# Starting credits on the DMA and pick semaphores of the raw-Bass deformable-convolution pipeline, with every matching wait shifted

A Trainium2 kernel in raw Bass, reviewed for correctness before it was run.

## The reference

~~~python
import numpy as np
import jax
import jax.numpy as jnp
def _softmax(x, axis=-1):
    return jax.nn.softmax(x, axis=axis)
def _gelu(x):
    return jax.nn.gelu(x, approximate=True)
def _silu(x):
    return jax.nn.silu(x)
def _sigmoid(x):
    return jax.nn.sigmoid(x)
def _layernorm(x, axis=-1, eps=1e-5):
    m = jnp.mean(x, axis=axis, keepdims=True)
    v = jnp.var(x, axis=axis, keepdims=True)
    return (x - m) / jnp.sqrt(v + eps)
def _scatter_add(tgt, idx, src, axis=0):
    return tgt.at[idx].add(src)
def _segment_sum(src, seg, n):
    return jax.ops.segment_sum(src, seg, n)
kernel_name = 'mk_conv_preact_d1_conv_nchw32_f48b06'
def setup_inputs(seed: int = 0):
    np.random.seed(seed)
    _w = jnp.asarray
    def _rec_inputs():
        import jax
        import jax.numpy as jnp
        _gk = jax.random.key(seed)
        x = -9.26e-05 + 0.9999 * jax.random.normal(jax.random.fold_in(_gk, 1), (8, 32, 384, 384), jnp.float32)
        return x
    x = _rec_inputs()
    def _L0_conv_setup():
        import jax, jax.numpy as jnp
        import numpy as np
        B, C, H, W = (8, 32, 384, 384)
        PLANES, K, P, D, OFFSET = (32, 3, 1, 1, 1)
        def conv2d(x, w, b, pad, dil=1):
            out = jax.lax.conv_general_dilated(x, w, window_strides=(1, 1), padding=[(pad, pad), (pad, pad)], rhs_dilation=(dil, dil), dimension_numbers=('NCHW', 'OIHW', 'NCHW'))
            return out + b[None, :, None, None]
        def reflect(t, rng):
            two = 2.0 * rng
            m = jnp.mod(jnp.abs(t), two)
            r = jnp.where(m > rng, two - m, m)
            return jnp.clip(r, 0.0, rng)
        key = jax.random.key(seed)
        k1, k2, k3 = jax.random.split(key, 3)
        x = jax.random.normal(k1, (B, C, H, W), dtype=jnp.float32)
        koff = 2 * OFFSET + 1
        w_off = jax.random.normal(k2, (2 * C, C, koff, koff), dtype=jnp.float32) * (1.0 / np.sqrt(C * koff * koff))
        b_off = jnp.zeros((2 * C,), dtype=jnp.float32)
        w_dcn = jax.random.normal(k3, (PLANES, C, K, K), dtype=jnp.float32) * (1.0 / np.sqrt(C * K * K))
        b_dcn = jnp.zeros((PLANES,), dtype=jnp.float32)
        return {'x': x, 'w_off': w_off, 'b_off': b_off, 'w_dcn': w_dcn, 'b_dcn': b_dcn}
    _L0_conv_all = _L0_conv_setup()
    _L0_conv_in = {k: v for k, v in _L0_conv_all.items() if k in ('w_off', 'b_off', 'w_dcn', 'b_dcn', )}
    del _L0_conv_all
    return {
        "x": x,
        "L0_conv_w_off": _L0_conv_in["w_off"],
        "L0_conv_b_off": _L0_conv_in["b_off"],
        "L0_conv_w_dcn": _L0_conv_in["w_dcn"],
        "L0_conv_b_dcn": _L0_conv_in["b_dcn"],
    }
def reference(x, L0_conv_w_off, L0_conv_b_off, L0_conv_w_dcn, L0_conv_b_dcn):
    import jax
    import jax.numpy as jnp
    def _L0_conv_ref(x, w_off, b_off, w_dcn, b_dcn):
        import jax, jax.numpy as jnp
        import numpy as np
        B, C, H, W = (8, 32, 384, 384)
        PLANES, K, P, D, OFFSET = (32, 3, 1, 1, 1)
        def conv2d(x, w, b, pad, dil=1):
            out = jax.lax.conv_general_dilated(x, w, window_strides=(1, 1), padding=[(pad, pad), (pad, pad)], rhs_dilation=(dil, dil), dimension_numbers=('NCHW', 'OIHW', 'NCHW'))
            return out + b[None, :, None, None]
        def reflect(t, rng):
            two = 2.0 * rng
            m = jnp.mod(jnp.abs(t), two)
            r = jnp.where(m > rng, two - m, m)
            return jnp.clip(r, 0.0, rng)
        b, c, h, w = x.shape
        n = b * c
        off = (jax.nn.sigmoid(conv2d(x, w_off, b_off, OFFSET * D, D)) - 0.5) * (2.0 * OFFSET)
        off = off.reshape(n, 2, h, w)
        offx = off[:, 0] / (w - 1)
        offy = off[:, 1] / (h - 1)
        gy_base = jnp.arange(h, dtype=jnp.float32) / (h - 1) * 2.0 - 1.0
        gx_base = jnp.arange(w, dtype=jnp.float32) / (w - 1) * 2.0 - 1.0
        gx = gx_base[None, None, :] - offx
        gy = gy_base[None, :, None] - offy
        ix = reflect((gx + 1.0) * 0.5 * (w - 1), float(w - 1))
        iy = reflect((gy + 1.0) * 0.5 * (h - 1), float(h - 1))
        ix0 = jnp.floor(ix)
        iy0 = jnp.floor(iy)
        wx = ix - ix0
        wy = iy - iy0
        i0 = jnp.clip(ix0, 0, w - 1).astype(jnp.int32)
        i1 = jnp.clip(ix0 + 1, 0, w - 1).astype(jnp.int32)
        j0 = jnp.clip(iy0, 0, h - 1).astype(jnp.int32)
        j1 = jnp.clip(iy0 + 1, 0, h - 1).astype(jnp.int32)
        planes = x.reshape(n, h, w)
        nidx = jnp.arange(n)[:, None, None]
        v00 = planes[nidx, j0, i0]
        v01 = planes[nidx, j0, i1]
        v10 = planes[nidx, j1, i0]
        v11 = planes[nidx, j1, i1]
        sampled = v00 * (1 - wy) * (1 - wx) + v01 * (1 - wy) * wx + v10 * wy * (1 - wx) + v11 * wy * wx
        out = sampled.reshape(b, c, h, w)
        return conv2d(out, w_dcn, b_dcn, P, D)
    def _gn(v, G=16, eps=1e-5):
        B_, C_, H_, W_ = v.shape
        g = v.reshape(B_, G, C_ // G, H_, W_)
        m = jnp.mean(g, axis=(2, 3, 4), keepdims=True)
        s = jnp.var(g, axis=(2, 3, 4), keepdims=True)
        return ((g - m) / jnp.sqrt(s + eps)).reshape(v.shape)
    def _ln_c(v, eps=1e-6):
        m = jnp.mean(v, axis=1, keepdims=True)
        s = jnp.var(v, axis=1, keepdims=True)
        return (v - m) / jnp.sqrt(s + eps)
    def _ln_t(v, eps=1e-5):
        m = jnp.mean(v, axis=-1, keepdims=True)
        s = jnp.var(v, axis=-1, keepdims=True)
        return (v - m) / jnp.sqrt(s + eps)
    def _to_tokens(v):
        B_, C_, H_, W_ = v.shape
        return v.reshape(B_, C_, H_ * W_).transpose(0, 2, 1)
    def _from_tokens(t, like):
        B_, C_, H_, W_ = like.shape
        return t.transpose(0, 2, 1).reshape(B_, C_, H_, W_)
    x = x + _L0_conv_ref(_gn(x), L0_conv_w_off, L0_conv_b_off, L0_conv_w_dcn, L0_conv_b_dcn)
    return x
_drawn_inputs = setup_inputs
def setup_inputs(seed=0):
    import zlib
    import numpy as np
    out = dict(_drawn_inputs(seed))
    spreads = {'L0_conv_b_off': (0.0, 0.268), 'L0_conv_b_dcn': (0.0, 0.1)}
    factors = {}
    for name, (base, spread) in spreads.items():
        noise = np.random.default_rng([zlib.crc32(name.encode()), seed]).standard_normal(out[name].shape)
        drawn = base * np.exp(spread * noise) if base else spread * noise
        out[name] = jnp.asarray(drawn.astype(out[name].dtype))
    for name, factor in factors.items():
        out[name] = (out[name] * factor).astype(out[name].dtype)
    return out
~~~

## The kernel before

This version passed the check below.

~~~python
from contextlib import ExitStack
import concourse.bass as bass
from concourse import mybir
B, C, H, W = 8, 32, 384, 384
KW = 3
GROUP = 2
EPS = 1e-5
QR = 4
P = QR * C
G = 2
SR = G * QR
STEPS = H // SR
U = 6
ITERS = STEPS // U
WP = W + 2
HALF = P // 2
NX, NR, NN, NT, NU, NO = 6, 2, 3, 2, 2, 2
CREDIT = 6
BANDS = P // C
SPAN = H * W // BANDS
CH = 512
NCH = SPAN // CH
CPI = NCH // ITERS
PER_STEP = [0, 2, 2, 2, 2, 1]
assert sum(PER_STEP) == CPI and len(PER_STEP) == U and STEPS % U == 0 and NCH % ITERS == 0
OX, OY, OUTC = 0, 1, 2
CONSTS = 2 * KW + QR + 2
INNER, TOP, BOTTOM = 0, 1, 2
def conv_kernel(nc, x, w_all, bias_all, avg_src, avg_dst, out):
    f32 = mybir.dt.float32
    u32 = mybir.dt.uint32
    ALU = mybir.AluOpType
    ACT = mybir.ActivationFunctionType
    def rows(t, b, row0, step=QR):
        v = t[bass.ds(b, 1), :, :, :].rearrange("b c h w -> (b c) h w")
        return v[:, bass.ds(row0, G, step) if step != 1 else bass.ds(row0, G), :]
    xs = x.rearrange("b c (q r) w -> b (c q) (r w)", q=BANDS)
    ctx = ExitStack()
    with ctx:
        def sb(name, shape, dt=f32):
            return ctx.enter_context(nc.sbuf_tensor(name, shape, dt))
        def ps(name, shape):
            return ctx.enter_context(nc.psum_tensor(name, shape, f32))
        def sem(name):
            return ctx.enter_context(nc.semaphore(name))
        x0 = sb("x0", [P, NX, G, W])
        xn = sb("xn", [P, NR, 2, G, W])
        CENTRE, UP, MID, DOWN = 0, 1, 2, 3
        norm = sb("norm", [P, NN, 4, G, WP])
        near = sb("near", [P, NT, 3, G, WP])
        shift = sb("shift", [P, NT, 2, G, WP])
        pick = sb("pick", [P, NT, 2, G, WP])
        samp = sb("samp", [P, NU, G, WP])
        samp_up = sb("samp_up", [P, NU, G, WP])
        samp_dn = sb("samp_dn", [P, NU, G, WP])
        res = sb("res", [P, NO, G, W])
        stat_in = sb("stat_in", [P, 2, CPI * CH])
        stats = sb("stats", [P, NCH, 6])
        mv = sb("mv", [P, 2])
        dev = sb("dev", [P, 4])
        gvar = sb("gvar", [P, 1])
        minus_half = sb("minus_half", [P, 1])
        coef = sb("coef", [P, 2])
        wt = sb("wt", [P, 3, 3, KW, HALF])
        bias = sb("bias", [P, 3])
        a_src = sb("a_src", [P, P])
        a_dst = sb("a_dst", [P, P])
        p_off = [ps(f"p_off{k}", [P, G, 512]) for k in range(2)]
        p_out = ps("p_out", [P, G, 512])
        p_stat = ps("p_stat", [P, 512])
        consts_in = sem("consts_in")
        zeroed = sem("zeroed")
        weights_seq = sem("weights_seq")
        var_ready = sem("var_ready")
        root_done = sem("root_done")
        weights_ready = sem("weights_ready")
        pads_ready = sem("pads_ready")
        rows_in = [sem("rows_in_even"), sem("rows_in_odd")]
        moved = [sem("moved_even"), sem("moved_odd")]
        dn_last = [sem("dn_last_even"), sem("dn_last_odd")]
        stored = [sem("stored_even"), sem("stored_odd")]
        stat_got = [sem("stat_got_0"), sem("stat_got_1")]
        stat_seq = sem("stat_seq")
        stat_agg = sem("stat_agg")
        mean_mm = sem("mean_mm")
        dev_seq = sem("dev_seq")
        group_mm = sem("group_mm")
        coef_ready = sem("coef_ready")
        norm_done = sem("norm_done")
        near_pre = sem("near_pre")
        off_mm = [sem("xoff_mm"), sem("yoff_mm")]
        tanh_done = [sem("xtanh_done"), sem("ytanh_done")]
        size_done = [sem("xsize_done"), sem("ysize_done")]
        pick_done = [sem("xpick_done"), sem("ypick_done")]
        v_near = sem("v_near")
        v_centre = sem("v_centre")
        v_corner = sem("v_corner")
        v_xdiff = sem("v_xdiff")
        v_xprod = sem("v_xprod")
        v_xlerp = sem("v_xlerp")
        v_ydiff = sem("v_ydiff")
        v_yprod = sem("v_yprod")
        samp_done = sem("samp_done")
        out_mm = sem("out_mm")
        out_done = sem("out_done")
        held = {"sp": sem("sp_held"), "dve": sem("dve_held")}
        def hold(eng, name, semaphore, value):
            eng.wait_ge(semaphore, value)
            eng.sem_inc(held[name], 1)
        block = ctx.enter_context(nc.Block())
        ROWS_IN, MOVED, LAST, STORED = 3 * QR * 16, 5 * 16, 16, QR * 16
        def uses(b, i, u):
            return b * (STEPS // 2) + i * (U // 2) + u // 2 + 1
        def image(eng, step):
            with eng.Fori(0, B) as b:
                for u in range(U):
                    step(b, 0, u, u if u < 2 else None, u)
                with eng.Fori(1, ITERS - 1) as i:
                    for u in range(U):
                        step(b, i, i * U + u, None, u)
                for u in range(U):
                    s = STEPS - U + u
                    step(b, ITERS - 1, s, s if s >= STEPS - 2 else None, u)
        @block.sync
        def _(sp):
            sp.wait_ge(zeroed, 4)
            for ro in range(2):
                for ky in range(KW):
                    kr = ro + ky
                    sp.dma_start(
                        wt[kr * C:(kr + 1) * C, INNER, :, :, ro * C:(ro + 1) * C].rearrange("k u d m -> k (u d) m"),
                        w_all[ky].rearrange("u d k m -> k (u d) m")).then_inc(consts_in, 16)
            for r in range(QR):
                sp.dma_start(bias[r * C:(r + 1) * C, :], bias_all).then_inc(consts_in, 16)
            sp.dma_start(a_src[:, :], avg_src).then_inc(consts_in, 16)
            sp.dma_start(a_dst[:, :], avg_dst).then_inc(consts_in, 16)
            def load(b, row0, slot_x, slot_n, first, last):
                for r in range(QR):
                    sp.dma_start(x0[r * C:(r + 1) * C, slot_x], rows(x, b, row0 + r)).then_inc(rows_in[slot_n], 16)
                for r in range(QR):
                    src = rows(x, b, 1, QR - 2) if first and r == 0 else rows(x, b, row0 + r - 1)
                    sp.dma_start(xn[r * C:(r + 1) * C, slot_n, 0], src).then_inc(rows_in[slot_n], 16)
                for r in range(QR):
                    src = rows(x, b, H - QR, QR - 2) if last and r == QR - 1 else rows(x, b, row0 + r + 1)
                    sp.dma_start(xn[r * C:(r + 1) * C, slot_n, 1], src).then_inc(rows_in[slot_n], 16)
            for i in range(ITERS):
                if i >= 2:
                    sp.wait_ge(stat_seq, (i - 1) * CPI)
                sp.dma_start(stat_in[:, i % 2, :], xs[0, :, i * CPI * CH:(i + 1) * CPI * CH]).then_inc(stat_got[i % 2], 16)
            load(0, 0, 0, 0, True, False)
            load(0, SR, 1, 1, False, False)
            def step(b, i, m, s, u):
                n = b * STEPS + m
                nxt = (b + 1) % B
                if u == 0:
                    hold(sp, "sp", stat_seq, (b + 1) * NCH + i * CPI)
                    sp.dma_start(stat_in[:, 0, :],
                                 xs[bass.ds(nxt, 1), :, bass.ds(i * (CPI * CH), CPI * CH)].rearrange("b p f -> (b p) f")
                                 ).then_inc(stat_got[0], 16)
                hold(sp, "sp", out_done, n - 3 + CREDIT)
                hold(sp, "sp", norm_done, n + 1)
                edge = s is not None and s >= STEPS - 2
                bb, row = (nxt, (s + 2 - STEPS) * SR) if edge else (b, (m + 2) * SR)
                load(bb, row, (u + 2) % NX, u % NR, edge and row == 0,
                     isinstance(m, int) and m + 2 == STEPS - 1)
                hold(sp, "sp", samp_done, n + 1 + CREDIT)
                hold(sp, "sp", out_mm, n - 1 + CREDIT)
                a, z = u % NU, (u - 1) % NU
                sp.dma_start(samp_up[C:P, a], samp[0:P - C, a]).then_inc(moved[a], 16)
                sp.dma_start(samp_up[0:C, a, 1:G], samp[P - C:P, a, 0:G - 1]).then_inc(moved[a], 16)
                above = samp[P - C:P, a, G - 1] if s == 0 else samp[P - C:P, z, G - 1]
                if s == 0:
                    above = samp[0:C, a, 0]
                sp.dma_start(samp_up[0:C, a, 0], above).then_inc(moved[a], 16)
                sp.dma_start(samp_dn[0:P - C, a], samp[C:P, a]).then_inc(moved[a], 16)
                sp.dma_start(samp_dn[P - C:P, a, 0:G - 1], samp[0:C, a, 1:G]).then_inc(moved[a], 16)
                if s != 0:
                    sp.dma_start(samp_dn[P - C:P, z, G - 1], samp[0:C, a, 0]).then_inc(dn_last[z], 16)
                if s == STEPS - 1:
                    sp.dma_start(samp_dn[P - C:P, a, G - 1], samp[0:C, a, 0]).then_inc(dn_last[a], 16)
                def store(n, row0, u):
                    hold(sp, "sp", out_done, n + 1 + CREDIT)
                    for r in range(QR):
                        sp.dma_start(rows(out, b, row0 + r), res[r * C:(r + 1) * C, u % NO]).then_inc(stored[u % NO], 16)
                if s not in (0, 1):
                    store(n - 2, (m - 2) * SR, u)
                if s == STEPS - 1:
                    store(n - 1, (STEPS - 2) * SR, u - 1)
                    store(n, (STEPS - 1) * SR, u)
            image(sp, step)
            for k in range(2):
                sp.wait_ge(stored[k], B * STEPS // 2 * STORED)
                sp.wait_ge(rows_in[k], (B * STEPS // 2 + 1) * ROWS_IN)
        @block.gpsimd
        def _(pool):
            for t in (norm, near, shift):
                nc.gpsimd.memset(t[:], 0.0).then_inc(pads_ready, 1)
            nc.gpsimd.memset(pick[:], 1.0).then_inc(pads_ready, 1)
            nc.gpsimd.memset(minus_half[:], -0.5).then_inc(pads_ready, 1)
            pool.wait_ge(pads_ready, 5)
            def root(images):
                pool.wait_ge(var_ready, images)
                nc.gpsimd.tensor_tensor(coef[:, 0:1], gvar[:, :], minus_half[:, :], ALU.pow).then_inc(root_done, 1)
            root(1)
            with pool.Fori(0, B) as b:
                root(b + 2)
        @block.scalar
        def _(act):
            act.wait_ge(pads_ready, 5)
            act.wait_ge(weights_ready, 2)
            def normalise(b, i, u):
                n, a = b * STEPS + i * U + u, u % NN
                act.wait_ge(rows_in[u % NR], uses(b, i, u) * ROWS_IN)
                act.wait_ge(samp_done, n - 2 + CREDIT)
                act.wait_ge(off_mm[1], n - 2 + CREDIT)
                nc.scalar.activation(norm[:, a, MID, :, 1:W + 1], x0[:, u % NX], ACT.Identity,
                                     bias=coef[:, 1:2], scale=coef[:, 0:1])
                for k, plane in ((0, UP), (1, DOWN)):
                    last = nc.scalar.activation(norm[:, a, plane, :, 1:W + 1], xn[:, u % NR, k], ACT.Identity,
                                                bias=coef[:, 1:2], scale=coef[:, 0:1])
                last.then_inc(norm_done, 1)
            def lay_out(n, u):
                a, t = u % NN, u % NT
                act.wait_ge(norm_done, n + 1)
                act.wait_ge(samp_done, n - 1 + CREDIT)
                for k, plane in enumerate((UP, MID, DOWN)):
                    nc.scalar.activation(near[:, t, k, :, 2:W + 1], norm[:, a, plane, :, 1:W], ACT.Copy)
                nc.scalar.activation(norm[:, a, CENTRE, :, 1:W + 1], norm[:, a, UP, :, 1:W + 1],
                                     ACT.Copy).then_inc(near_pre, 1)
            act.wait_ge(coef_ready, 1)
            normalise(0, 0, 0)
            lay_out(0, 0)
            def step(b, i, m, s, u):
                n = b * STEPS + m
                t = u % NT
                act.wait_ge(samp_done, n - 1 + CREDIT)
                for k in range(2):
                    lo = 1 if k == 0 else 0
                    act.wait_ge(off_mm[k], n + 1 + CREDIT)
                    nc.scalar.activation(shift[:, t, k, :, 1:W + 1], p_off[k][:, :, 0:W], ACT.Tanh,
                                         bias=bias[:, k:k + 1], scale=-0.5).then_inc(tanh_done[k], 1)
                    nc.scalar.activation(pick[:, t, k, :, 1 + lo:W + 1], p_off[k][:, :, lo:W], ACT.Relu,
                                         bias=bias[:, k:k + 1], scale=-0.5).then_inc(pick_done[k], 1)
                    act.wait_ge(tanh_done[k], n + 1)
                    nc.scalar.activation(shift[:, t, k, :, 1:W + 1], shift[:, t, k, :, 1:W + 1], ACT.Abs,
                                         scale=0.5).then_inc(size_done[k], 1)
                if s == STEPS - 1:
                    act.wait_ge(coef_ready, b + 2)
                normalise(b, i, u + 1)
                lay_out(n + 1, u + 1)
            image(act, step)
        @block.tensor
        def _(pe):
            pe.wait_ge(consts_in, 16 * CONSTS)
            pe.sem_inc(off_mm[0], CREDIT)
            pe.sem_inc(off_mm[1], CREDIT)
            pe.sem_inc(out_mm, CREDIT)
            def group_mean():
                nc.tensor.matmul(p_stat[:, 0:1], a_src[:, :], mv[:, 0:1], start=True, stop=True).then_inc(mean_mm, 1)
            def group_both():
                nc.tensor.matmul(p_stat[:, 2:4], a_dst[:, :], dev[:, 2:4], start=True, stop=True).then_inc(group_mm, 1)
            pe.wait_ge(stat_agg, 1)
            group_mean()
            pe.wait_ge(dev_seq, 3)
            group_both()
            pe.wait_ge(weights_ready, 2)
            def conv(dst, conv_no, above, below, first, last):
                for g in range(G):
                    for dx in range(KW):
                        for half, src in ((0, above), (1, below)):
                            v = TOP if first and g == 0 and half == 0 else \
                                BOTTOM if last and g == G - 1 and half == 1 else INNER
                            mm = nc.tensor.matmul(dst[half * HALF:(half + 1) * HALF, g, 0:W], wt[:, v, conv_no, dx, :],
                                                  src[:, g, dx:dx + W], start=(dx == 0), stop=(dx == KW - 1))
                return mm
            def offsets(n, u, first, last):
                a = u % NN
                pe.wait_ge(norm_done, n + 1)
                for k in range(2):
                    pe.wait_ge(pick_done[k], n)
                    conv(p_off[k], k, norm[:, a, UP], norm[:, a, DOWN], first, last).then_inc(off_mm[k], 1)
            def output(b, i, u, first, last):
                n, a = b * STEPS + i * U + u, u % NU
                pe.wait_ge(moved[a], uses(b, i, u) * MOVED)
                pe.wait_ge(dn_last[a], uses(b, i, u) * LAST)
                pe.wait_ge(out_done, n + CREDIT)
                conv(p_out, OUTC, samp_up[:, a], samp_dn[:, a], first, last).then_inc(out_mm, 1)
            def step(b, i, m, s, u):
                n = b * STEPS + m
                offsets(n, u, s == 0, s == STEPS - 1)
                if s == STEPS - 1:
                    pe.wait_ge(stat_agg, b + 2)
                    group_mean()
                if s not in (0, 1):
                    first_out = isinstance(m, int) and m == 2
                    output(b, i, u - 2, first_out, False)
                if s == STEPS - 1:
                    pe.wait_ge(dev_seq, (b + 2) * 3)
                    group_both()
                    output(b, i, u - 1, False, False)
                    output(b, i, u, False, True)
            image(pe, step)
        @block.vector
        def _(dve):
            nc.vector.memset(wt[:], 0.0).then_inc(zeroed, 1)
            nc.vector.memset(samp_up[:], 0.0).then_inc(zeroed, 1)
            nc.vector.memset(samp_dn[:], 0.0).then_inc(zeroed, 1)
            nc.vector.memset(samp[:], 0.0).then_inc(zeroed, 1)
            dve.wait_ge(consts_in, 16 * CONSTS)
            nc.vector.tensor_scalar(bias[:, 0:2], bias[:, 0:2], -0.5, None, ALU.mult).then_inc(weights_seq, 1)
            dve.wait_ge(weights_seq, 1)
            nc.vector.tensor_copy(wt[:, TOP], wt[:, INNER]).then_inc(weights_seq, 1)
            nc.vector.tensor_copy(wt[:, BOTTOM], wt[:, INNER]).then_inc(weights_seq, 1)
            dve.wait_ge(weights_seq, 3)
            nc.vector.memset(wt[0:C, TOP], 0.0).then_inc(weights_ready, 1)
            nc.vector.memset(wt[P - C:P, BOTTOM], 0.0).then_inc(weights_ready, 1)
            def bn(k, src):
                nc.vector.bn_stats(stats[:, k, :], src).then_inc(stat_seq, 1)
            def partition_stats(images):
                hold(dve, "dve", stat_seq, images * NCH)
                nc.vector.bn_aggr(mv[:, :], stats[:, :, :].rearrange("p k s -> p (k s)")).then_inc(stat_agg, 1)
            def deviation(images):
                dve.wait_ge(stat_agg, images)
                dve.wait_ge(mean_mm, images)
                nc.vector.tensor_tensor(dev[:, 0:1], mv[:, 0:1], p_stat[:, 0:1], ALU.subtract).then_inc(dev_seq, 1)
                nc.vector.tensor_copy(dev[:, 2:3], mv[:, 0:1]).then_inc(dev_seq, 1)
                dve.wait_ge(dev_seq, images * 3 - 1)
                nc.vector.scalar_tensor_tensor(dev[:, 3:4], dev[:, 0:1], dev[:, 0:1], mv[:, 1:2],
                                               ALU.mult, ALU.add).then_inc(dev_seq, 1)
            def coefficients(images, normalised):
                dve.wait_ge(group_mm, images)
                if normalised is not None:
                    dve.wait_ge(norm_done, normalised)
                nc.vector.tensor_scalar(gvar[:, :], p_stat[:, 3:4], EPS, None, ALU.add).then_inc(var_ready, 1)
                dve.wait_ge(root_done, images)
                nc.vector.scalar_tensor_tensor(coef[:, 1:2], p_stat[:, 2:3], -1.0, coef[:, 0:1],
                                               ALU.mult, ALU.mult).then_inc(coef_ready, 1)
            for k in range(NCH):
                if k % CPI == 0:
                    dve.wait_ge(stat_got[k // CPI % 2], (k // CPI // 2 + 1) * 16)
                bn(k, stat_in[:, k // CPI % 2, k % CPI * CH:(k % CPI + 1) * CH])
            partition_stats(1)
            deviation(1)
            coefficients(1, None)
            dve.sem_inc(samp_done, CREDIT)
            dve.sem_inc(out_done, CREDIT)
            def sample(b, i, u, first):
                n = b * STEPS + i * U + u
                a, t, z = u % NN, u % NT, u % NU
                hold(dve, "dve", near_pre, n + 1)
                hold(dve, "dve", pick_done[0], n + 1)
                for k, plane in enumerate((UP, MID, DOWN)):
                    pk = nc.vector.copy_predicated(near[:, t, k, :, 1:W], pick[:, t, 0, :, 1:W].bitcast(u32),
                                                   norm[:, a, plane, :, 2:W + 1])
                pk.then_inc(v_near, 1)
                hold(dve, "dve", pick_done[1], n + 1)
                nc.vector.copy_predicated(norm[:, a, CENTRE, :, 1:W + 1], pick[:, t, 1, :, 1:W + 1].bitcast(u32),
                                          norm[:, a, DOWN, :, 1:W + 1]).then_inc(v_centre, 1)
                hold(dve, "dve", v_near, n + 1)
                nc.vector.copy_predicated(near[:, t, 0, :, 1:W + 1], pick[:, t, 1, :, 1:W + 1].bitcast(u32),
                                          near[:, t, 2, :, 1:W + 1]).then_inc(v_corner, 1)
                base = norm[:, a, CENTRE:MID + 1:MID - CENTRE, :, :].rearrange("p k g w -> p k (g w)")
                pair = near[:, t, 0:2, :, :].rearrange("p k g w -> p k (g w)")
                tx = shift[:, t, 0:1].rearrange("p k g w -> p k (g w)").broadcast_to([P, 2, G * WP])
                ty = shift[:, t, 1].rearrange("p g w -> p (g w)")
                dve.wait_ge(v_corner, n + 1)
                dve.wait_ge(v_centre, n + 1)
                nc.vector.tensor_tensor(pair, pair, base, ALU.subtract).then_inc(v_xdiff, 1)
                dve.wait_ge(v_xdiff, n + 1)
                dve.wait_ge(size_done[0], n + 1)
                nc.vector.tensor_tensor(pair, tx, pair, ALU.mult).then_inc(v_xprod, 1)
                dve.wait_ge(v_xprod, n + 1)
                nc.vector.tensor_tensor(pair, base, pair, ALU.add).then_inc(v_xlerp, 1)
                chosen, middle = (near[:, t, k].rearrange("p g w -> p (g w)") for k in range(2))
                dve.wait_ge(v_xlerp, n + 1)
                nc.vector.tensor_tensor(chosen, chosen, middle, ALU.subtract).then_inc(v_ydiff, 1)
                dve.wait_ge(v_ydiff, n + 1)
                dve.wait_ge(size_done[1], n + 1)
                nc.vector.tensor_tensor(chosen, ty, chosen, ALU.mult).then_inc(v_yprod, 1)
                dve.wait_ge(v_yprod, n + 1)
                dve.wait_ge(moved[z], uses(b, i, u - 2) * MOVED)
                dve.wait_ge(moved[1 - z], uses(b, i, u - 1) * MOVED)
                if not first:
                    dve.wait_ge(dn_last[1 - z], uses(b, i, u - 3) * LAST)
                nc.vector.tensor_tensor(samp[:, z].rearrange("p g w -> p (g w)"), middle, chosen, ALU.add).then_inc(samp_done, 1)
            def result(b, i, u):
                n = b * STEPS + i * U + u
                dve.wait_ge(out_mm, n + 1 + CREDIT)
                dve.wait_ge(stored[u % NO], uses(b, i, u - 2) * STORED)
                nc.vector.scalar_tensor_tensor(res[:, u % NO], p_out[:, :, 0:W], bias[:, 2:3], x0[:, u % NX],
                                               ALU.add, ALU.add).then_inc(out_done, 1)
            def step(b, i, m, s, u):
                n = b * STEPS + m
                def some_stats():
                    first = sum(PER_STEP[:u])
                    for k in range(first, first + PER_STEP[u]):
                        if k == first:
                            dve.wait_ge(stat_got[0], (ITERS // 2 + b * ITERS + i + 1) * 16)
                        bn_at(i, k)
                def bn_at(i, k):
                    dst = stats[:, bass.ds(i * CPI + k, 1), :].rearrange("p k s -> p (k s)")
                    nc.vector.bn_stats(dst, stat_in[:, 0, k * CH:(k + 1) * CH]).then_inc(stat_seq, 1)
                if s == STEPS - 1:
                    some_stats()
                    partition_stats(b + 2)
                sample(b, i, u, s == 0)
                if s == STEPS - 1:
                    deviation(b + 2)
                else:
                    some_stats()
                if s not in (0, 1):
                    result(b, i, u - 2)
                if s == STEPS - 1:
                    coefficients(b + 2, (b + 1) * STEPS)
                    result(b, i, u - 1)
                    result(b, i, u)
            image(dve, step)
def kernel(x, L0_conv_w_off, L0_conv_b_off, L0_conv_w_dcn, L0_conv_b_dcn):
    import numpy as np
    import concourse.bacc as bacc
    from concourse.bass_utils import run_bass_kernel_spmd
    x, w_off, b_off, w_dcn, b_dcn = (np.ascontiguousarray(a) for a in (
        x, L0_conv_w_off, L0_conv_b_off, L0_conv_w_dcn, L0_conv_b_dcn))
    w_all = np.stack([w_off[0::2], w_off[1::2], w_dcn])
    w_all = np.ascontiguousarray(w_all.transpose(3, 0, 4, 2, 1))
    bias_all = np.ascontiguousarray(np.stack([b_off[0::2], b_off[1::2], b_dcn], axis=1))
    source = np.arange(P) // BANDS // GROUP
    target = np.arange(P) % C // GROUP
    share = np.float32(1 / (GROUP * BANDS))
    avg_src = np.where(source[:, None] == source[None, :], share, np.float32(0))
    avg_dst = np.where(source[:, None] == target[None, :], share, np.float32(0))
    nc = bacc.Bacc("TRN2", target_bir_lowering=False, num_devices=1)
    arrays = {"x": x, "w_all": w_all, "bias_all": bias_all, "avg_src": avg_src, "avg_dst": avg_dst}
    args = [nc.dram_tensor(f"in_{k}", a.shape, mybir.dt.from_np(a.dtype), kind="ExternalInput").ap()
            for k, a in arrays.items()]
    out = nc.dram_tensor("out", x.shape, mybir.dt.float32, kind="ExternalOutput").ap()
    conv_kernel(nc, *args, out)
    r = run_bass_kernel_spmd(nc, [{f"in_{k}": a for k, a in arrays.items()}], core_ids=[0])
    return r.results[0]["out"]
~~~

## The change

The pipeline reuses its buffers in rotation, and the first trips wait on uses that never happened. Four semaphore families (`moved`, `dn_last`, `stored`, `pick_done`) still let those trips through with a wait of zero. The change gives each of them an opening credit of one full use, or `CREDIT` for `pick_done`, as `off_mm`, `out_mm`, `samp_done` and `out_done` already have. Every wait on them rises by the same amount, so each one asks for a positive count and the schedule stays the same.

~~~diff
--- before.py
+++ after.py
@@ -186,11 +186,15 @@
                     store(n - 2, (m - 2) * SR, u)
                 if s == STEPS - 1:
                     store(n - 1, (STEPS - 2) * SR, u - 1)
                     store(n, (STEPS - 1) * SR, u)
+            for k in range(2):
+                sp.sem_inc(moved[k], MOVED)
+                sp.sem_inc(dn_last[k], LAST)
+                sp.sem_inc(stored[k], STORED)
             image(sp, step)
             for k in range(2):
-                sp.wait_ge(stored[k], B * STEPS // 2 * STORED)
+                sp.wait_ge(stored[k], (B * STEPS // 2 + 1) * STORED)
                 sp.wait_ge(rows_in[k], (B * STEPS // 2 + 1) * ROWS_IN)
         @block.gpsimd
         def _(pool):
             for t in (norm, near, shift):
@@ -226,8 +230,10 @@
                 for k, plane in enumerate((UP, MID, DOWN)):
                     nc.scalar.activation(near[:, t, k, :, 2:W + 1], norm[:, a, plane, :, 1:W], ACT.Copy)
                 nc.scalar.activation(norm[:, a, CENTRE, :, 1:W + 1], norm[:, a, UP, :, 1:W + 1],
                                      ACT.Copy).then_inc(near_pre, 1)
+            act.sem_inc(pick_done[0], CREDIT)
+            act.sem_inc(pick_done[1], CREDIT)
             act.wait_ge(coef_ready, 1)
             normalise(0, 0, 0)
             lay_out(0, 0)
             def step(b, i, m, s, u):
@@ -276,14 +282,14 @@
             def offsets(n, u, first, last):
                 a = u % NN
                 pe.wait_ge(norm_done, n + 1)
                 for k in range(2):
-                    pe.wait_ge(pick_done[k], n)
+                    pe.wait_ge(pick_done[k], n + CREDIT)
                     conv(p_off[k], k, norm[:, a, UP], norm[:, a, DOWN], first, last).then_inc(off_mm[k], 1)
             def output(b, i, u, first, last):
                 n, a = b * STEPS + i * U + u, u % NU
-                pe.wait_ge(moved[a], uses(b, i, u) * MOVED)
-                pe.wait_ge(dn_last[a], uses(b, i, u) * LAST)
+                pe.wait_ge(moved[a], (uses(b, i, u) + 1) * MOVED)
+                pe.wait_ge(dn_last[a], (uses(b, i, u) + 1) * LAST)
                 pe.wait_ge(out_done, n + CREDIT)
                 conv(p_out, OUTC, samp_up[:, a], samp_dn[:, a], first, last).then_inc(out_mm, 1)
             def step(b, i, m, s, u):
                 n = b * STEPS + m
@@ -347,14 +353,14 @@
             def sample(b, i, u, first):
                 n = b * STEPS + i * U + u
                 a, t, z = u % NN, u % NT, u % NU
                 hold(dve, "dve", near_pre, n + 1)
-                hold(dve, "dve", pick_done[0], n + 1)
+                hold(dve, "dve", pick_done[0], n + 1 + CREDIT)
                 for k, plane in enumerate((UP, MID, DOWN)):
                     pk = nc.vector.copy_predicated(near[:, t, k, :, 1:W], pick[:, t, 0, :, 1:W].bitcast(u32),
                                                    norm[:, a, plane, :, 2:W + 1])
                 pk.then_inc(v_near, 1)
-                hold(dve, "dve", pick_done[1], n + 1)
+                hold(dve, "dve", pick_done[1], n + 1 + CREDIT)
                 nc.vector.copy_predicated(norm[:, a, CENTRE, :, 1:W + 1], pick[:, t, 1, :, 1:W + 1].bitcast(u32),
                                           norm[:, a, DOWN, :, 1:W + 1]).then_inc(v_centre, 1)
                 hold(dve, "dve", v_near, n + 1)
                 nc.vector.copy_predicated(near[:, t, 0, :, 1:W + 1], pick[:, t, 1, :, 1:W + 1].bitcast(u32),
@@ -377,17 +383,17 @@
                 dve.wait_ge(v_ydiff, n + 1)
                 dve.wait_ge(size_done[1], n + 1)
                 nc.vector.tensor_tensor(chosen, ty, chosen, ALU.mult).then_inc(v_yprod, 1)
                 dve.wait_ge(v_yprod, n + 1)
-                dve.wait_ge(moved[z], uses(b, i, u - 2) * MOVED)
-                dve.wait_ge(moved[1 - z], uses(b, i, u - 1) * MOVED)
+                dve.wait_ge(moved[z], (uses(b, i, u - 2) + 1) * MOVED)
+                dve.wait_ge(moved[1 - z], (uses(b, i, u - 1) + 1) * MOVED)
                 if not first:
-                    dve.wait_ge(dn_last[1 - z], uses(b, i, u - 3) * LAST)
+                    dve.wait_ge(dn_last[1 - z], (uses(b, i, u - 3) + 1) * LAST)
                 nc.vector.tensor_tensor(samp[:, z].rearrange("p g w -> p (g w)"), middle, chosen, ALU.add).then_inc(samp_done, 1)
             def result(b, i, u):
                 n = b * STEPS + i * U + u
                 dve.wait_ge(out_mm, n + 1 + CREDIT)
-                dve.wait_ge(stored[u % NO], uses(b, i, u - 2) * STORED)
+                dve.wait_ge(stored[u % NO], (uses(b, i, u - 2) + 1) * STORED)
                 nc.vector.scalar_tensor_tensor(res[:, u % NO], p_out[:, :, 0:W], bias[:, 2:3], x0[:, u % NX],
                                                ALU.add, ALU.add).then_inc(out_done, 1)
             def step(b, i, m, s, u):
                 n = b * STEPS + m
~~~

## The check

The check is the build for the chip, then a run in the instruction-level simulator with its race detector on. The run must end, and the outputs must be finite and agree with the reference within bounds. The ways it can end:

A. it passes
B. a data race: two accesses to the same memory (SBUF, PSUM or DRAM) that nothing orders, a PSUM bank conflict among them
C. a semaphore race: a wait that different increments can meet, or an increment or clear that is not ordered with a wait and can change what the wait sees
D. deadlock or hang: instructions wait on each other for ever, whether the build finds the cycle, the simulator stops, or the run times out
E. NaN or inf turns up in an output or on the way
F. wrong values: finite, but they differ from the reference by more than the check allows
G. a read of memory that was never written or still holds another tile's data, or an access out of bounds
H. the build refuses the kernel: no space, an operand or instruction that the hardware rules do not allow, or a check of the builder such as low-precision accumulation
I. the chip stops the program with an error

## The review, before the run

The edit touches only semaphore counts. No tile, slice, operand, dtype or arithmetic instruction changes, so the question is whether every credit is matched and every wait keeps its meaning.

**Coverage of waits.**
- `moved` is waited on in PE `output` and twice in DVE `sample`.
- `dn_last` is waited on in `output` and once in `sample`.
- `stored` is waited on in `result` and in SP's tail.
- `pick_done` is waited on in PE `offsets` and in two DVE `hold` calls.
- All nine carry the shift, and no old threshold remains.

**First trips.** `uses(0,0,-2)` is 0 and `uses(0,0,-1)` is 0.
- `sample(0)` asks 80 of both `moved` semaphores, and `sp.sem_inc(moved[k], MOVED)` gives exactly 80.
- `sample(1)` asks `moved[0]` for 160, which is the credit plus five DMAs of 16. It asks `dn_last[0]` for 16.
- `sample(2)` asks `dn_last[1]` for 16.
- `result(0)` and `result(1)` ask `stored` for 64.
- `offsets(0)` asks `pick_done` for 6, and `sample(0)` asks for 7.

**Totals.** There are 48 steps per image and 24 per parity. The tail asks `stored[k]` for (8·24+1)·64 = 12352, which equals credit plus stores. `moved` ends at 15440. `rows_in` already reached 37056 in the passing version, so range is not new.

**Deadlock.** The SP credits come before `image(sp, step)`. Before them SP waits only on `zeroed` and on initial `stat_seq` counts, which DVE produces without touching the four families. ACT's credit follows `pads_ready` and `weights_ready`, neither of which depends on `pick_done`. No cycle is added.

**Semaphore races on `moved`.** Now both SP and DMA completions increment it.
- The credit precedes every DMA issue in SP program order.
- The wait for 80 cannot be met by the step-0 DMAs instead, because they are issued after `hold(sp, "sp", samp_done, n + 1 + CREDIT)`, which follows that DVE wait.
- For PE, the next DMAs on the same slot are issued at step n+2 after `out_mm` reaches n+1+CREDIT. Output n has then already passed its wait.
- Each threshold therefore equals the whole sum that can have arrived.

**`dn_last`.**
- `sample(n)` waits for use n-3, and the next increment of that parity comes in SP step n, after `samp_done` n+1.
- At the last step `dn_last[1]` is raised for sample 47 only after output 45, since `out_mm` must show 46 outputs.
- The one wait that could be overshot, at s = 0, is still skipped by `if not first`.

**`stored`.** The stores of n are issued after `out_done` n+1, which follows the wait in `result(n)`.

**`pick_done`.** The credit and all later increments come from ACT in order, the same form as `pe.sem_inc(off_mm[0], CREDIT)` followed by matmul increments. ACT may run ahead of DVE's wait, but the producer is a single in-order engine, as before.

**Buffer reuse.** `samp`, `samp_up`, `samp_dn`, `res`, `pick` and `p_off` keep the same happens-before edges, because credit and threshold cancel. Uninitialised reads, PSUM bank use and numerics are unchanged.

**Build.** The amounts 80, 16 and 64 are positive multiples of 16. `sem_inc` is already used with 6. The register expressions gain only a constant, and the indices in `u // 2` remain Python integers.

**Least trust:** the three `sp.sem_inc` calls on DMA semaphores. The Trainium skill's "DMA: Bandwidth & Descriptors" advises dedicating a semaphore to DMA and having it at 0 at its first DMA use, and these start at 80, 16 and 64. A tool that enforces this, or treats SP and its queue as unordered producers, would object. By ordering and by count the credits are sound: each is a whole use, and completion still needs the full increments of every DMA.

Chances: A 77%, B 3%, C 9%, D 3%, E 1%, F 1%, G 1%, H 4%, I 1%.

Forecast: A.

## The result

The version passed the check.

## Which parts matter

Each of these was run through the same check:

- the change without its part at lines 190 to 192 (from `image(sp, step)`) of the kernel before: deadlocked ("DeadlockException: Deadlock detected! / simulate(): machine quiescent with 10 timeline(s) still parked — deadlock: /   core 0 I-1672: parked on SemWait { wait: SyncWait { sync_type: semaphore, id: 103, ant_name: Some("var_ready"), wait_mode: sem_ge_reg, wait_value: None, wait_reg: Some("Pool_tmp_1669") }, receive_overhead_ns: 35 }")
- the change without its part at lines 280 to 285 (from `pe.wait_ge(pick_done[k], n)`) of the kernel before: failed with a data race ("RaceCondition: Single-core race (core 0) / READ(samp_up) without proper synchronization with prior op WRITE(samp_up) that updates moved_even to 96, but this READ only waited on moved_even >= 80. The prior op is SDMA packets on HWDGE queue of SP (qSPDynamicHW) engines 0,1,2,3,4,5,6,7,8,9,10,11,12,13,14,15 (#57 on engine 0). / Prior Instruction I-183 :  SP DMACopy out=[dt.float32@samp_up_set+49408:[[1544, 96], [1, 772]]] in=[dt.float32@samp_set:[[1544, 96], [1, 772]]] queue=qSPDynamicHW mode=Copy oob_is_err=True cce_op=AluOpType.bypass single_packet=False ")
- the change without its part at lines 381 to 389 (from `dve.wait_ge(moved[z], uses(b, i, u - 2) * MOVED)`) of the kernel before: failed with a data race ("RaceCondition: Single-core race (core 0) / WRITE(samp) without proper synchronization with prior op READ(samp) that updates moved_even to 96, but this WRITE only waited on moved_even >= 80. The prior op is SDMA packets on HWDGE queue of SP (qSPDynamicHW) engines 0,1,2,3,4,5,6,7,8,9,10,11,12,13,14,15 (#57 on engine 0). / Prior Instruction I-183 :  SP DMACopy out=[dt.float32@samp_up_set+49408:[[1544, 96], [1, 772]]] in=[dt.float32@samp_set:[[1544, 96], [1, 772]]] queue=qSPDynamicHW mode=Copy oob_is_err=True cce_op=AluOpType.bypass single_packet=False ant_d")

## Why

The change adds a starting credit to four semaphore families and raises every wait on them by the same amount. It holds because every wait rose by exactly the credit of its semaphore (one whole use, or `CREDIT` for `pick_done`) and none was left at its old value.

**`moved`, first trips.** `uses(0,0,-2)` and `uses(0,0,-1)` are 0, so `sample(0)` asks both `moved` semaphores for 80. `sp.sem_inc(moved[k], MOVED)` supplies exactly that before `image(sp, step)`. The step-0 DMAs cannot meet this wait, because SP issues them after `hold(sp, "sp", samp_done, n + 1 + CREDIT)`, and DVE raises `samp_done` after its `moved` waits.

The run without the SP part deadlocked. In DVE code order the `moved` wait stands before the `samp_done` increment of the same sample. In SP code order the `samp_done` hold stands before the DMAs that raise `moved`. With no credit DVE waits for SP's DMAs while SP waits for DVE's `samp_done`. The one wait printed, `var_ready` on Pool, fits a consequence: `root(b + 2)` needs `coefficients` at the end of an image. The printed text does not show the `moved` wait itself.

**`moved`, the reader.** PE's `output` for n = 0 asks for (1 + 1)·80 = 160, the credit plus five DMAs of 16. Without the PE part it asked for 80, which the credit alone meets. The race report says so: the first DMA brings `moved_even` to 96, and the read "only waited on moved_even >= 80". The prior write starts at element 49408 = 32·1544, which is `samp_up[C:P, 0]`.

**`moved`, the rewriter.** `sample(2)` overwrites `samp[:, 0]` and now asks for (uses(0,0,0) + 1)·80 = 160. With the DVE part left out it asked for 80, and the detector reported the write against the same DMA's read of `samp`.

**Overshoot.** PE's wait for n cannot be filled by the next use of the slot. Those DMAs are issued in step n+2 after `hold(sp, "sp", out_mm, n - 1 + CREDIT)`, which there means output n is complete. Likewise the stores of n follow `out_done` n+1, which follows the `stored` wait in `result(n)`.

**`dn_last`.** `sample(n)` waits for use n−3. The next increment of that parity inside an image is use n−1, issued in SP step n after `samp_done` n+1. The one step where it could be overshot, s = 0, is skipped by `if not first`.

**`pick_done`.** ACT alone credits and raises it. PE's first `offsets` asks for 6, which the credit gives. ACT's first pick waits for `off_mm` 7, which follows that convolution.

**End.** The tail wait is (8·24 + 1)·64 = 12352, the credit plus 192 stores of 64. Left at 192·64 it could be met with the last store of each parity unfinished (not run).

**Not settled.** No run left out only the `pick_done` credit, or only DVE's two shifted `pick_done` holds. The two race runs each dropped several shifts, and each report names only `moved`, so the `dn_last`, `stored` and PE `pick_done` shifts rest on counting. The passing run does show that the detector accepts an SP `sem_inc` and DMA completions on one semaphore in this order.

## On a chip

The Trainium skill's "DMA: Bandwidth & Descriptors" says a DMA semaphore must be 0 at its first DMA use, while in this code `moved`, `dn_last` and `stored` hold 80, 16 and 64 when their first DMA is issued. The simulator accepted that; nothing shown tells whether a chip does.

## The review in hindsight

The forecast was right. The deciding step was to ask, for the waits on the DMA-raised semaphores, which increments could already have arrived, put for `moved` as "Each threshold therefore equals the whole sum that can have arrived." The left-out runs bear this out for `moved`: a threshold of 80 against a credit of 80 let the first DMA go unwaited, and with SP's credits missing the machine stopped.

The review also placed the credits correctly, by noting that before them SP waits only on `zeroed` and the initial `stat_seq` counts.

One real slip is in the coverage check. It says "All nine carry the shift", but its own list gives ten call sites: three on `moved`, two on `dn_last`, two on `stored` and three on `pick_done`. All ten are shifted in the diff, so the conclusion stands. In a change whose safety rests on leaving no wait behind, that count should be exact.

The place of least trust, credits on DMA semaphores, was a fair choice. The passing run settles it for the simulator and not for a chip.

## What to carry to other kernels

When a semaphore gets a starting credit, list every wait on it on every engine, the tail included, and check that each rose by exactly the credit. One left behind is met a credit too early, and the consumer can then race a producer that has not finished, as the two race runs show for `moved`. Check too that the credit is issued before anything that depends on the first wait it opens; the run without SP's credits deadlocked. Then show that no later increment can arrive in time to meet an earlier threshold, unless the increments come in order, as those of `pick_done`, all from a single engine, do. On a semaphore that DMAs raise, a credit also goes against the rule given under On a chip, and a pass in the simulator does not settle that.
